# A change to a kernel

A Trainium2 kernel in raw Bass. Each change is traced through the code before it is run; then its result is given, and at the end why.

## The inputs

From the reference program:

~~~python
kernel_name = 'mk_early_fusion_d4_tok_img1024_r4_436ead'
~~~

The reference program's inputs, by name, type and shape:

~~~text
x: float32 [4, 1, 512, 256]
txt: float32 [4, 32, 256]
L0_tok_W_qkv: float32 [256, 768]
L0_tok_b_qkv: float32 [768]
L0_tok_W_out: float32 [256, 256]
L0_tok_b_out: float32 [256]
L0_tok_ln_gamma: float32 [256]
L0_tok_ln_beta: float32 [256]
L0_attn_Wqkv: float32 [768, 256]
L0_attn_Wout: float32 [256, 256]
L0_attn_alpha: float32 [16, 8]
L0_attn_beta: float32 [16, 8]
L0_ffn_t_emb: float32 [4, 256]
L0_ffn_sw1: float32 [256, 512]
L0_ffn_sb1: float32 [512]
L0_ffn_sw3: float32 [256, 512]
L0_ffn_sb3: float32 [512]
L0_ffn_sw2: float32 [512, 256]
L0_ffn_sb2: float32 [256]
L0_ffn_w1: float32 [8, 256, 256]
L0_ffn_b1: float32 [8, 256]
L0_ffn_w2: float32 [8, 256, 256]
L0_ffn_b2: float32 [8, 256]
L1_attn_Wq: float32 [256, 256]
L1_attn_Wk: float32 [256, 256]
L1_attn_Wv: float32 [256, 256]
L1_attn_Wo: float32 [256, 256]
L1_ffn_enc_w: float32 [256, 512]
L1_ffn_enc_b: float32 [512]
L1_ffn_s2c_w: float32 [512, 64]
L1_ffn_s2c_b: float32 [64]
L1_ffn_r_w1: float32 [64, 64]
L1_ffn_r_b1: float32 [64]
L1_ffn_r_w2: float32 [64, 8]
L1_ffn_r_b2: float32 [8]
L1_ffn_e_w1: float32 [8, 64, 256]
L1_ffn_e_b1: float32 [8, 256]
L1_ffn_e_w2: float32 [8, 256, 64]
L1_ffn_e_b2: float32 [8, 64]
L1_ffn_c2s_w: float32 [64, 512]
L1_ffn_c2s_b: float32 [512]
L1_ffn_dec_w: float32 [512, 256]
L1_ffn_dec_b: float32 [256]
L1_ffn_ln_g: float32 [256]
L1_ffn_ln_b: float32 [256]
L2_attn_Wq: float32 [256, 1024]
L2_attn_Wk: float32 [256, 1024]
L2_attn_Wv: float32 [256, 1024]
L2_attn_Wr: float32 [1024, 256]
L2_ffn_ln1_g: float32 [256]
L2_ffn_ln1_b: float32 [256]
L2_ffn_Wqkv: float32 [256, 768]
L2_ffn_bqkv: float32 [768]
L2_ffn_Wo: float32 [256, 256]
L2_ffn_bo: float32 [256]
L2_ffn_ln2_g: float32 [256]
L2_ffn_ln2_b: float32 [256]
L2_ffn_gate_w: float32 [256, 8]
L2_ffn_W1: float32 [8, 256, 1024]
L2_ffn_b1: float32 [8, 1024]
L2_ffn_W2: float32 [8, 1024, 256]
L2_ffn_b2: float32 [8, 256]
L2_ffn_rW1: float32 [256, 1024]
L2_ffn_rb1: float32 [1024]
L2_ffn_rW2: float32 [1024, 256]
L2_ffn_rb2: float32 [256]
L2_ffn_coef_w: float32 [256, 2]
L2_ffn_coef_b: float32 [2]
L3_attn_ln_g: float32 [256]
L3_attn_ln_b: float32 [256]
L3_attn_w_qkv: float32 [768, 256]
L3_attn_b_qkv: float32 [768]
L3_attn_w_ent: float32 [1, 256]
L3_attn_b_ent: float32 [1]
L3_attn_w_out: float32 [256, 256]
L3_attn_b_out: float32 [256]
L3_ffn_w12: float32 [8, 1024, 256]
L3_ffn_w3: float32 [8, 256, 512]
L3_ffn_gate_w: float32 [8, 256]
~~~

## The kernel

This version passes the check below. Parts that the changes do not touch are left out, as marked.

~~~python
import concourse.bass as bass
from concourse import mybir
from contextlib import ExitStack, contextmanager
F32 = mybir.dt.float32
BF16 = mybir.dt.bfloat16
F32R = mybir.dt.float32r
ALU = mybir.AluOpType
ACT = mybir.ActivationFunctionType
AX = mybir.AxisListType
P = 128
B = 4
S_IMG, S_TXT = 512, 32
T = S_IMG + S_TXT
D = 256
KC = D // P
NH = 16
HD = 16
HD2 = 64
E = 8
BANK = 512
VW = 32
# ... lines 22 to 40 left out
STACKS = {"k": (K_PARTS, PART_ROWS), "q": (Q_PARTS, P), "b": (BIAS_PARTS, P)}
CONSTS16 = [("ident", P), ("hard_q", P), ("hard_k", P), ("soft_q", P), ("soft_k", P)]
def columns(table):
    at, out = 0, {}
    for name, n in table:
        out[name] = (at, n)
        at += n
    return out, at
# ... lines 49 to 54 left out
def stage(nc, label):
    numbers = []
    with ExitStack() as scope:
        def sb(name, shape, dt):
            return scope.enter_context(nc.sbuf_tensor(f"{label}_{name}", shape, dt))
        def sem(name):
            s = scope.enter_context(nc.semaphore(f"{label}_{name}"))
            numbers.append(s.num)
            return s
# ... lines 64 to 68 left out
        self.eng, self.sem, self.n = eng, sem, 0
# ... lines 70 to 73 left out
def layer_norm(nc, env, label, src, dst, n, eps, gamma=None, beta=None, add_to=None,
               prefetch=()):
# ... lines 76 to 78 left out
    with stage(nc, label) as (block, sb, sem):
# ... lines 80 to 82 left out
        prefetched = sem("prefetched")
        if prefetch:
            @block.sync
            def _(sp):
                for to, of in prefetch:
                    sp.dma_start(to, of).then_inc(prefetched, 16)
                sp.wait_ge(prefetched, 16 * len(prefetch))
# ... lines 90 to 92 left out
        def _(pe):
            for i, (a, b) in enumerate(pieces):
                for c in range(KC):
                    mm = pe.matmul(ps[:, i, 0:half], env["c"]("mean"), src[:, c, a:b],
# ... lines 97 to 105 left out
        def _(act):
            act.preload_act_table_set("natural_log_exp_and_others")
            for i, (a, b) in enumerate(pieces):
                act.wait_ge(centered, i + 1)
                act.activation(square[:, :, a:b], dst[:, :, a:b], ACT.Square).then_inc(squared, 1)
# ... lines 111 to 116 left out
        def _(dve):
            chain = Chain(dve, step)
            for i, (a, b) in enumerate(pieces):
                dve.wait_ge(mean_ready, i + 1)
                for c in range(KC):
                    v = dve.tensor_tensor(dst[:, c, a:b], src[:, c, a:b], ps[:, i, 0:half], ALU.subtract)
                v.then_inc(centered, 1)
            for i, (a, b) in enumerate(pieces):
                dve.wait_ge(rstd_ready, i + 1)
                for c in range(KC):
                    chain(dve.tensor_tensor(dst[:, c, a:b], dst[:, c, a:b], rstd[:, i, :], ALU.mult))
                    if gamma:
                        chain(dve.tensor_scalar(dst[:, c, a:b], dst[:, c, a:b], vec(gamma, c), vec(beta, c),
                                                ALU.mult, ALU.add))
                    if add_to is not None:
                        chain(dve.tensor_tensor(add_to[:, c, a:b], add_to[:, c, a:b], dst[:, c, a:b], ALU.add))
def mixed(main, others):
    out, n = [], 0
    for k, step in enumerate(main):
        out.append(step)
        upto = len(others) * (k + 1) // len(main)
        out += others[n:upto]
        n = upto
    return out
def attention_order(wide, poly, bias, heads, nch, parts):
    groups = NH // heads
    def stacks(g, h):
        return [("stack", side, g, h) for side in "kq"]
    def maxima(g, h):
        return [] if poly else [("smax", g, h, t) for t in range(nch)]
# ... lines 147 to 149 left out
    def sums(g, t, part):
        last = t == nch - 1 and part == parts[t] - 1
        return [("av", g, t, part)] + ([("ocopy", g)] if last else [])
    steps = []
    if wide:
        values = [("value", t, w) for w in range(2) for t in range(nch)]
        steps += stacks(0, 0) + values[:1] + mixed(values[1:], maxima(0, 0) + stacks(1, 0)) + [("mrow", 0, 0)]
        before = None
        for g in range(groups):
            more = maxima(g + 1, 0) if g + 1 < groups else []
            for t in range(nch):
                steps.append(("prob", g, t, 0))
                if t == nch - 1 and g + 1 < groups:
# ... lines 163 to 165 left out
                    for part in range(parts[before[1]]):
                        steps += sums(*before, part)
                before = (g, t)
                share = (2, 1, 2, 0, 0)[t]
                steps += more[:share]
                more = more[share:]
        for part in range(parts[nch - 1]):
            steps += sums(*before, part)
    else:
# ... lines 175 to 182 stand in the diff
            probs = [("prob", g, t, h) for t in range(nch) for h in range(heads)]
            main = mixed(probs, ahead(g + 1) if g + 1 < groups else [])
            for s in main:
                steps.append(s)
                if s[0] != "prob":
                    continue
                _, _, t, h = s
                if t == 0 and h == 1:
                    steps += deferred
# ... lines 192 to 194 left out
                if t == 1 and h == 0 and g:
                    steps.append(("norm", g - 1))
                if h == heads - 1:
                    before = (g, t)
        for part in range(parts[nch - 1]):
            steps += sums(*before, part)
        steps.append(("norm", groups - 1))
    out, uses = [], 0
    for s in steps:
        if s is None:
            continue
        if s[0] not in ("av", "ocopy"):
            s, uses = (*s, uses), uses + 1
        out.append(s)
    return out
def attention(nc, env, label, x, n, wqkv, out, causal=False, poly=False, bias=False, wide=False,
              bq="zero", bk="zero", bv=None, gate=None, exp_scale=1.0, prefetch=()):
# ... lines 212 to 222 left out
    nch = len(toks)
# ... lines 224 to 238 left out
    steps = attention_order(wide, poly, bias, heads, nch, [len(q_pieces(t)) for t in range(nch)])
    with stage(nc, label) as (block, sb, sem):
        sides = () if wide else ("kqb" if bias else "kq")
        high = {s: sb(f"high_{s}", [P, KC, n], F32R) for s in sides}
        low = {s: sb(f"low_{s}", [P, KC, n], F32R) for s in sides}
# ... lines 244 to 247 left out
        value = sb("value", [P, nch, NH, HD2 if wide else VW], F32)
# ... lines 249 to 252 left out
        maxes = sb("maxes", [P, nch, heads], F32)
        mneg = sb("mneg", [P, nch, heads], F32)
        mrest = sb("mrest", [P, nch, heads], F32)
        mparts = [sb(f"mparts{i}", [P, nch, heads, 3], BF16) for i in range(2)]
        gates = sb("gates", [P, nch], F32)
        filled = [sem(f"filled{i}") for i in range(slots)]
        set_up, prefetched = sem("set_up"), sem("prefetched")
        high_ready, low_ready = {s: sem(f"high_ready_{s}") for s in sides}, {s: sem(f"low_ready_{s}") for s in sides}
# ... lines 261 to 268 left out
        last_reader = {("dense", s): low_ready[s] for s in sides}
        last_reader |= {("stack", "k"): k_stacked, ("stack", "q"): q_stacked, "value": values_read,
                        "smax": maxes_taken, "mrow": mrows_ready, "prob": exps_ready, "norm": logs_ready}
        kind_of = {step[-1]: tuple(step[:2]) if step[0] in ("dense", "stack") else step[0]
# ... lines 273 to 277 left out
        def mask_into(pe, use, pieces, t, mask):
            lo = toks[t][1]
            first = toks[t][0] + lo
            for i, a, b in pieces:
                u, v = max(a, first), min(b, first + P - lo)
                if u < v:
                    mm = pe.matmul(ps[:, bank(use, i), u - a:v - a], c16("ident"),
                                   mask[:, lo + u - first:lo + v - first],
                                   start=False, stop=True, skip_group_check=True)
            return mm
        if prefetch:
            @block.sync
            def _(sp):
                for dst, src in prefetch:
                    sp.dma_start(dst, src).then_inc(prefetched, 16)
                sp.wait_ge(prefetched, 16 * len(prefetch))
        @block.tensor
        def _(pe):
            for step in steps:
# ... lines 297 to 299 left out
                if kind == "dense":
                    _, side, mc, _ = step
                    for i, (a, b) in enumerate(halves):
                        if side == "b":
                            mm = pe.matmul(ps[:, bank(use, i), 0:b - a], env["alpha_beta"][0:24, mc * P:mc * P + P],
                                           c32("trig")[0:24, a:b], start=True, stop=True)
                            continue
                        off = (D if side == "k" else 0) + mc * P
# ... lines 308 to 311 left out
                elif kind == "value":
# ... lines 313 to 320 left out
                elif kind == "stack":
                    _, side, g, h, _ = step
                    head = g * heads + h
                    if not wide and head % 8 == 0:
                        pe.wait_ge(low_ready[side], head // 8 + 1)
                        if bias and side == "q":
                            pe.wait_ge(low_ready["b"], head // 8 + 1)
                    for i, (a, b) in enumerate(halves):
                        if wide:
                            off = (2 * NH * hd if side == "k" else 0) + 2 * head * hd
# ... lines 331 to 333 left out
                            continue
                        chain = [(side, 0, high), (side, 1, low)]
                        if bias and side == "q":
                            chain += [("b", 0, high), ("b", 1, low)]
                        for j, (s, no, part) in enumerate(chain):
                            pick = env["pick_parts"](s, no, head % 8)
# ... lines 340 to 393 left out
                elif kind == "av":
                    _, g, t, part = step
                    lo = toks[t][1]
                    block_no = g * nch + t
                    if part == 0:
                        if block_no == 0:
                            pe.wait_ge(values_ready if gate else values_read, nch * (2 if wide else 1))
# ... lines 401 to 405 left out
                    start, stop = t == 0, t == nch - 1
                    i, u, v = q_pieces(t)[part]
                    o = u - (cut if i else 0)
                    if wide:
                        for at, w in ((HD2 * (g % 2), value[lo:P, t, g, :]), (HD2 * (1 - g % 2), ones[lo:P, :])):
                            mm = pe.matmul(ps[at:at + HD2, sum_banks + i, o:o + v - u], w,
                                           prob[lo:P, block_no % 2, u:v], start=start, stop=stop,
                                           skip_group_check=True)
                    else:
                        for h in range(heads):
                            mm = pe.matmul(ps[VW * h:VW * h + VW, sum_banks + i, o:o + v - u],
                                           value[lo:P, t, g * heads + h, :],
# ... lines 418 to 429 left out
        def _(act):
            for step in steps:
                kind, use = step[0], step[-1]
                if kind == "dense":
                    _, side, mc, _ = step
                    act.wait_ge(filled[use % slots], use // slots + 1)
                    b = vec({"q": bq, "k": bk, "b": "zero"}[side], mc)
                    act.activation(two(high[side][:, mc, :]), both(use, 0, P, n // 2), ACT.Identity, bias=b)\
                        .then_inc(high_ready[side], 1)
                elif kind == "value" and gate:
# ... lines 440 to 444 left out
                elif kind == "stack":
                    _, side, g, h, _ = step
                    if wide:
                        act.wait_ge(filled[use % slots], use // slots + 1)
                        if side == "q":
                            act.activation(two(qst2[g % 2][0:hd, h, :]), both(use, 0, hd, n // 2), ACT.Copy)
                        dst, done = (kst, k_high) if side == "k" else (qst, q_high)
                        act.activation(two(dst[g % 2][:, h, :]), both(use, 0, P, n // 2), ACT.Copy).then_inc(done, 1)
                    elif side == "k":
                        act.wait_ge(filled[use % slots], use // slots + 1)
                        rows = HD2 if bias else PART_ROWS
                        act.activation(two(kst[g % 2][0:rows, h, :]), both(use, 0, rows, n // 2), ACT.Copy)\
                            .then_inc(k_stacked, 1)
                elif kind == "prob":
                    _, g, t, h, _ = step
                    lo = toks[t][1]
                    block_no = g * nch + t
# ... lines 462 to 466 left out
                    dst = prob[lo:P, (block_no % 2) * heads + h, :]
# ... lines 468 to 472 left out
                    if len(pieces) == 2 and pieces[0][2] - pieces[0][1] == pieces[1][2] - pieces[1][1]:
                        act.activation(two(dst[:, pieces[0][1]:n]), both(use, lo, P, pieces[0][2] - pieces[0][1]),
                                       func, **args).then_inc(exps_ready, 1)
                    else:
                        for i, u, v in pieces:
                            e = act.activation(dst[:, u:v], ps[lo:P, bank(use, i), 0:v - u], func, **args)
                        e.then_inc(exps_ready, 1)
                elif kind == "ocopy":
                    g = step[1]
                    act.wait_ge(probs_used, (g + 1) * nch)
                    k = sum_banks
                    if wide:
                        at, pair = HD2 * (g % 2), g // 2
                        if pair >= 2:
                            act.wait_ge(inv_ready, pair - 1)
                        act.activation(two(osum[at:at + HD2, pair % 2, :]),
                                       ps[HD2 - at:P - at, k:k + 2, 0:cut], ACT.Ln)
                        act.activation(two(out[at:at + HD2, pair, :]), ps[at:at + HD2, k:k + 2, 0:cut], ACT.Copy)\
# ... lines 491 to 496 left out
                        continue
                    if g >= 2:
                        act.wait_ge(normalised, g - 1)
                    if cut * 2 == n:
                        act.activation(two(osum[:, g % 2, :]), ps[:, k:k + 2, 0:cut], ACT.Copy).then_inc(sums_copied, 1)
                    else:
                        act.activation(osum[:, g % 2, 0:cut], ps[:, k, 0:cut], ACT.Copy)
                        act.activation(osum[:, g % 2, cut:n], ps[:, k + 1, 0:n - cut], ACT.Copy)\
                            .then_inc(sums_copied, 1)
                elif kind == "mrow":
# ... lines 507 to 510 left out
                    src = ps[:, b0:b0 + k, :].bitcast(BF16)
                    act.activation(qst2[g % 2][MAX_ROW:MAX_ROW + 3, h:h + k, :],
                                   src[MAX_ROW:MAX_ROW + 3, :, 0:n], ACT.Copy).then_inc(mrows_ready, 1)
# ... lines 514 to 523 left out
        def _(pool):
# ... lines 525 to 528 left out
            else:
                chain(pool.memset(value[:, :, :, :], 0.0))
                chain(pool.memset(value[:, :, :, HD:HD + 1], 1.0))
                pool.memset(maxes[:, :, :], 0.0).then_inc(set_up, 1)
                pool.wait_ge(set_up, 1)
            for i in range(2):
# ... lines 535 to 546 left out
                else:
                    continue
# ... lines 549 to 551 left out
            for step in steps:
                kind = step[0]
                if kind == "prob" and poly:
                    _, g, t, h, _ = step
                    a, lo = toks[t]
                    block_no = g * nch + t
# ... lines 558 to 563 left out
                elif kind == "norm":
                    g = step[1]
                    pool.wait_ge(inv_ready, g + 1)
                    if poly:
                        pool.wait_ge(masked, (g + 1) * nch * heads)
# ... lines 569 to 574 left out
        def _(dve):
            chain = Chain(dve, dve_step)
            for no, step in enumerate(steps):
                if no == next(k for k, s in enumerate(steps) if s[0] != "dense"):
                    dve.wait_ge(set_up, 1)
                kind, use = step[0], step[-1]
                if kind == "dense":
                    _, side, mc, _ = step
                    dve.wait_ge(high_ready[side], mc + 1)
                    dve.scalar_tensor_tensor(out=two(low[side][:, mc, :]), in0=both(use, 0, P, n // 2),
                                             scalar=vec({"q": bq, "k": bk, "b": "zero"}[side], mc),
                                             in1=two(high[side][:, mc, :].bitcast(F32)), op0=ALU.add,
                                             op1=ALU.subtract).then_inc(low_ready[side], 1)
                elif kind == "value":
# ... lines 589 to 592 left out
                    src = ps[lo:P, bank(use, 0), 0:nh * hd].rearrange("p (h d) -> p h d", h=nh)
                    dst = value[lo:P, t, w * nh:(w + 1) * nh, 0:hd]
                    if bv:
# ... lines 596 to 598 left out
                        v = dve.tensor_tensor(dst, src, bias_row, ALU.add)
                    else:
                        v = dve.tensor_copy(dst, src)
                    v.then_inc(values_read, 1)
                    if gate:
# ... lines 604 to 606 left out
                        dve.tensor_scalar(dst, dst, gates[lo:P, t:t + 1], None, ALU.mult).then_inc(values_ready, 1)
                elif kind == "stack" and wide:
                    _, side, g, h, _ = step
                    if side == "k":
                        dve.wait_ge(k_high, g + 1)
                        dve.tensor_tensor(two(kst2[g % 2][0:hd, h, :]), both(use, 0, hd, n // 2),
                                          two(kst[g % 2][0:hd, h, :].bitcast(F32)), ALU.subtract).then_inc(k_stacked, 1)
                    else:
                        dve.wait_ge(q_high, g + 1)
                        dve.tensor_tensor(two(qst[g % 2][hd:P, h, :]), both(use, hd, P, n // 2),
                                          two(qst[g % 2][hd:P, h, :].bitcast(F32)), ALU.subtract).then_inc(q_stacked, 1)
                elif kind == "stack" and step[1] == "q":
                    _, side, g, h, _ = step
# ... lines 620 to 622 left out
                elif kind == "smax":
# ... lines 624 to 628 left out
                    if t == nch - 1 and (wide or h % 2):
# ... lines 630 to 634 left out
                        chain(dve.tensor_tensor(r, m, out3[:, :, :, 0], ALU.subtract))
                        chain(dve.tensor_copy(out3[:, :, :, 1], r))
                        dve.tensor_tensor(out3[:, :, :, 2], r, out3[:, :, :, 1], ALU.subtract)\
                            .then_inc(mparts_ready, 1)
                elif kind == "prob" and poly:
                    _, g, t, h, _ = step
                    lo = toks[t][1]
                    block_no = g * nch + t
# ... lines 643 to 645 left out
def out_projection(nc, env, label, o, n, wo, res, dst, bo="zero", factor=None, parts=4):
    ps, vec = env["ps"], env["vec"]
    pieces = [(0, n // 2), (n // 2, n)]
    with stage(nc, label) as (block, sb, sem):
# ... lines 650 to 660 left out
        def _(dve):
            chain = Chain(dve, step)
            for mc in range(KC):
                dve.wait_ge(projected, mc + 1)
                src = ps[:, 2 * mc:2 * mc + 2, 0:n // 2]
                r = res[:, mc, 0:n].rearrange("p (i w) -> p i w", i=2)
                d = dst[:, mc, 0:n].rearrange("p (i w) -> p i w", i=2)
                if factor is None:
                    chain(dve.scalar_tensor_tensor(out=d, in0=src, scalar=vec(bo, mc), in1=r, op0=ALU.add, op1=ALU.add))
                else:
                    chain(dve.tensor_scalar(scaled[:, :, :], src, vec(bo, mc), factor, ALU.add, ALU.mult))
                    chain(dve.tensor_tensor(d, r, scaled[:, :, :], ALU.add))
def hash_ffn(nc, env, label, x, h, w):
# ... lines 674 to 678 left out
    steps = [(k, f) for f in range(fc) for k in "ab"] + [("c", mc) for mc in range(KC)]
    for e in range(E):
        steps.append(("u", e))
        if e:
            steps.append(("d", e - 1))
    steps.append(("d", E - 1))
# ... lines 685 to 687 left out
    with stage(nc, label) as (block, sb, sem):
        w1 = sb("w1", [P, E, KC, D], F32)
        w2 = sb("w2", [P, E, KC, D], F32)
        gated = sb("gated", [P, fc, n], F32)
# ... lines 692 to 696 left out
        w1_loaded = [sem(f"w1_loaded{e}") for e in range(E)]
# ... lines 698 to 700 left out
        def _(sp):
            for e in range(E):
                sp.dma_start(w1[:, e, :, :], w["f0_w1"][e].rearrange("(c p) n -> p c n", p=P)).then_inc(w1_loaded[e], 16)
                sp.dma_start(w2[:, e, :, :], w["f0_w2"][e].rearrange("(c p) n -> p c n", p=P)).then_inc(w2_loaded[e], 16)
        @block.tensor
        def _(pe):
            for use, (kind, k) in enumerate(steps):
# ... lines 708 to 716 left out
                elif kind == "c":
                    pe.wait_ge(gated_ready, fc)
                    for i, (a, b) in enumerate(pieces):
                        for f in range(fc):
                            mm = pe.matmul(ps[:, 2 * s + i, 0:half], w["f0_sw2"][:, f, k * P:k * P + P],
                                           gated[:, f, a:b], start=(f == 0), stop=(f == fc - 1))
                elif kind == "u":
                    pe.wait_ge(w1_loaded[k], 16)
                    for f in range(KC):
                        for c in range(KC):
                            mm = pe.matmul(ps[:, 2 * s + f, 0:2 * per].rearrange("p (r j) -> p r j", r=2),
                                           w1[:, k, c, f * P:f * P + P], mine(x, c, k),
# ... lines 729 to 738 left out
        def _(act):
            for use, (kind, k) in enumerate(steps):
# ... lines 741 to 747 left out
                elif kind == "u":
                    act.wait_ge(filled[s], use // slots + 1)
                    if k >= 2:
                        u2 = steps.index(("d", k - 2))
# ... lines 752 to 759 left out
        def _(dve):
            chain = Chain(dve, step)
            for use, (kind, k) in enumerate(steps):
                s = use % slots
                src = ps[:, 2 * s:2 * s + 2, 0:half]
                if kind == "b":
                    dve.wait_ge(filled[s], use // slots + 1)
                    dve.wait_ge(silu_ready, k + 1)
                    dve.scalar_tensor_tensor(out=gated[:, k, :].rearrange("p (i w) -> p i w", i=2), in0=src,
# ... lines 769 to 773 left out
                elif kind == "c":
                    dve.wait_ge(filled[s], use // slots + 1)
                    chain(dve.tensor_scalar(tmp[:, :].rearrange("p (i w) -> p i w", i=2), src, vec("f0_sb2", k), 0.5,
# ... lines 777 to 787 left out
def dense_layers(nc, env, label, layers):
# ... lines 789 to 791 left out
    steps = [(li, mc) for li, layer in enumerate(layers) for mc in range(layer[4])]
    with stage(nc, label) as (block, sb, sem):
# ... lines 794 to 796 left out
        def _(pe):
            for use, (li, mc) in enumerate(steps):
                src, rows, weight, m, _, _, _, _ = layers[li]
# ... lines 800 to 804 left out
                kcs = src.shape[1]
                for i in range(2):
                    for k in range(kcs):
                        mm = pe.matmul(ps[0:m, 2 * s + i, 0:half], weight[0:rows, k, mc * P:mc * P + m],
                                       src[0:rows, k, i * half:(i + 1) * half], start=(k == 0), stop=(k == kcs - 1))
                mm.then_inc(filled[s], 1)
        @block.scalar
        def _(act):
            for use, (li, mc) in enumerate(steps):
                _, _, _, m, _, dst, func, b = layers[li]
                s = use % slots
                act.wait_ge(filled[s], use // slots + 1)
                act.activation(dst[0:m, mc, :].rearrange("p (i w) -> p i w", i=2), ps[0:m, 2 * s:2 * s + 2, 0:half],
                               func, bias=vec(b, mc)[0:m]).then_inc(evacuated, 1)
def moe(nc, env, label, x, xrows, route_x, route_rows, route_w, route_b, top, w1, w2, hidden_chunks, outw, func,
        b1=None, b2=None, dense_expert=False, gated=False, finish=None,
        prefetch=()):
    ps, vec, c32, row = env["ps"], env["vec"], env["c"], env["row"]
    half = T // 2
    slots = 2
    toks = chunks(T)
    nt = len(toks)
    ne = E + (1 if dense_expert else 0)
    xk = x.shape[1]
    rk = route_x.shape[1]
    rw = E + (2 if dense_expert else 0)
# ... lines 831 to 843 stand in the diff
    with stage(nc, label) as (block, sb, sem):
        logits = sb("logits", [P, nt, rw], F32)
        names = ("left", "chosen", "first", "key", "weight", "pick1")
        left, chosen, first, key, weight, pick1 = [sb(k, [P, nt, E], F32) for k in names]
        top1, top2, mk, total, inv = [sb(k, [P, nt, 1], F32) for k in ("top1", "top2", "mk", "total", "inv")]
        cmax, csum, cinv = [sb(k, [P, nt, 1], F32) for k in ("cmax", "csum", "cinv")]
        coef = sb("coef", [P, nt, 2], F32)
        comb = sb("comb", [P, nt, 9], F32)
        comb_t = sb("comb_t", [9, T], F32)
        spread = sb("spread", [P, 2, T], F32)
        w1b = sb("w1b", [P, 2, xk, width], F32)
        w2_bufs = 1 if split else 2
        w2b = sb("w2b", [P, w2_bufs, hidden_chunks, outw], F32)
        hidden = sb("hidden", [P, hid_bufs, T], F32)
        if split:
            x_parts = [sb(f"x_{k}", [P, xk, T], F32R) for k in ("high", "low")]
            w1_parts = [sb(f"w1_{k}", [P, 2, xk, width], F32R) for k in ("high", "low")]
            w2_parts = [sb(f"w2_{k}", [P, 2, hidden_chunks, outw], F32R) for k in ("high", "low")]
            hidden_parts = [sb(f"hidden_{k}", [P, hid_bufs, T], F32R) for k in ("high", "low")]
        gate_act = sb("gate_act", [P, hid_bufs, T], F32) if gated else None
        w_route = sb("w_route", [P, rk, rw], F32)
        b2_rows = sb("b2_rows", [9, outw], F32) if b2 is not None else None
        filled = [sem(f"filled{i}") for i in range(slots)]
        logits_read, product_ready = sem("logits_read"), sem("product_ready")
        route_loaded, b2_loaded, prefetched = sem("route_loaded"), sem("b2_loaded"), sem("prefetched")
        w1_loaded = [sem(f"w1_loaded{i}") for i in range(2)]
        w2_loaded = [sem(f"w2_loaded{i}") for i in range(2)]
        chain_sem, logits_ready, exp_ready, diff_ready, comb_ready, comb_t_ready = map(
            sem, ("chain", "logits_ready", "exp_ready", "diff_ready", "comb_ready", "comb_t_ready"))
        cleared, spread_ready, act_ready, hidden_ready, expert_up, down_done, acc_ready, out_step = map(
            sem, ("cleared", "spread_ready", "act_ready", "hidden_ready", "expert_up", "down_done", "acc_ready",
# ... lines 875 to 896 stand in the diff
                    .then_inc(w2_loaded[e % 2], 16)
            if prefetch:
                sp.wait_ge(prefetched, 16 * len(prefetch))
        def last_read(use):
            kind, e, f = steps[use]
            no = e * hidden_chunks + f
            return {"logit": (logits_read, 1), "turn": (comb_t_ready, 2), "spread": (spread_ready, e + 1),
                    "up": (act_ready, no + 1), "up2": (product_ready, no + 1)}[kind]
        if split:
            @block.gpsimd
            def _(pool):
                chain = Chain(pool, pool_step)
# ... lines 909 to 914 stand in the diff
                        high, low = parts[0][:, e % 2, :, :], parts[1][:, e % 2, :, :]
                        raw = raw[:, e % raw.shape[1], :, :]
                        chain(pool.tensor_copy(high, raw))
                        pool.tensor_tensor(low, raw, high.bitcast(F32), ALU.subtract).then_inc(done, 1)
        def products(w, x):
            return ((w[0], x[0]), (w[0], x[1]), (w[1], x[0]))
        @block.tensor
        def _(pe):
            def down(e, f):
                pe.wait_ge(hidden_ready, e * hidden_chunks + f + 1)
                if f == 0 and split:
# ... lines 926 to 928 left out
                no = e * hidden_chunks + f
                last = no == ne * hidden_chunks - 1 and b2 is None
                for mc in range(mcs):
                    for i in range(2):
                        if split:
                            for j, (w, hid) in enumerate(products(w2_parts, hidden_parts)):
                                mm = pe.matmul(acc(mc, i), w[:, e % 2, f, mc * P:mc * P + om],
                                               hid[:, no % hid_bufs, i * half:(i + 1) * half],
                                               start=(no == 0 and j == 0), stop=(last and j == 2))
                            continue
                        mm = pe.matmul(acc(mc, i), w2b[:, e % 2, f, mc * P:mc * P + om],
                                       hidden[:, no % hid_bufs, i * half:(i + 1) * half], start=(no == 0), stop=last)
                mm.then_inc(down_done, 1)
            pending = []
            for use, (kind, e, f) in enumerate(steps):
# ... lines 944 to 946 left out
                if kind == "logit":
# ... lines 948 to 953 left out
                elif kind == "turn":
                    pe.wait_ge(comb_ready, 1)
                    for t, (a, rows) in enumerate(toks):
                        i = a // BANK
                        mm = pe.transpose(ps[0:9, 2 * s + i, a - i * BANK:a - i * BANK + rows], comb[0:rows, t, :],
                                          c32("ident")[0:rows, 0:rows])
                elif kind == "spread":
                    if e == 0:
                        pe.wait_ge(comb_t_ready, 2)
                    for i in range(2):
                        mm = pe.matmul(ps[:, 2 * s + i, 0:half], c32("pick")[0:9, e * P:e * P + P],
# ... lines 965 to 971 stand in the diff
                        pe.wait_ge(w1_loaded[e % 2], 16 * (e // 2 + 1))
                    off = (hidden_chunks * P if kind == "up2" else 0) + f * P
                    for i in range(2):
                        for k in range(xk):
                            if split:
                                for j, (w, xp) in enumerate(products(w1_parts, x_parts)):
                                    mm = pe.matmul(ps[:, 2 * s + i, 0:half], w[:, e % 2, k, off:off + P],
                                                   xp[:, k, i * half:(i + 1) * half], start=(k == 0 and j == 0),
                                                   stop=(k == xk - 1 and j == 2))
                                continue
                            mm = pe.matmul(ps[:, 2 * s + i, 0:half], w1b[0:xrows, e % 2, k, off:off + P],
                                           x[0:xrows, k, i * half:(i + 1) * half], start=(k == 0), stop=(k == xk - 1))
# ... lines 984 to 990 stand in the diff
            if b2 is not None:
                pe.wait_ge(b2_loaded, 16)
                for mc in range(mcs):
                    for i in range(2):
                        mm = pe.matmul(acc(mc, i), b2_rows[0:ne, mc * P:mc * P + om],
                                       comb_t[0:ne, i * half:(i + 1) * half], start=False, stop=True)
                mm.then_inc(acc_ready, 1)
            else:
                pe.wait_ge(down_done, ne * hidden_chunks)
                pe.sem_inc(acc_ready, 1)
        @block.scalar
        def _(act):
            def high_part(no):
                act.wait_ge(weighted, no + 1)
                if no >= hid_bufs:
# ... lines 1006 to 1013 stand in the diff
                a = act.activation(coef[:, :, :], coef[:, :, :], ACT.Exp)
            a.then_inc(exp_ready, 1)
            for use, (kind, e, f) in enumerate(steps):
                s = use % slots
                no = e * hidden_chunks + f
                src = ps[:, 2 * s:2 * s + 2, 0:half]
                if kind == "turn":
                    act.wait_ge(filled[s], use // slots + 1)
                    act.activation(comb_t[:, 0:BANK], ps[0:9, 2 * s, :], ACT.Copy).then_inc(comb_t_ready, 1)
                    act.activation(comb_t[:, BANK:T], ps[0:9, 2 * s + 1, 0:T - BANK], ACT.Copy).then_inc(comb_t_ready, 1)
                elif kind == "spread":
                    act.wait_ge(filled[s], use // slots + 1)
                    if e >= 2:
                        act.wait_ge(hidden_ready, (e - 1) * hidden_chunks)
                    act.activation(spread[:, e % 2, :].rearrange("p (i w) -> p i w", i=2), src, ACT.Copy)\
                        .then_inc(spread_ready, 1)
                elif kind == "up":
                    act.wait_ge(filled[s], use // slots + 1)
                    if no >= hid_bufs and split:
                        act.wait_ge(hidden_ready, no - hid_bufs + 1)
                    elif no >= hid_bufs:
                        act.wait_ge(down_done, no - hid_bufs + 1)
# ... lines 1036 to 1045 stand in the diff
            def low_part(no):
                dve.wait_ge(high_ready, no + 1)
                b = no % hid_bufs
                dve.tensor_tensor(hidden_parts[1][:, b, :], hidden[:, b, :], hidden_parts[0][:, b, :].bitcast(F32),
                                  ALU.subtract).then_inc(hidden_ready, 1)
            def over_experts(t):
                return t[:, :, 0:1].to_broadcast([P, nt, E])
            chain(dve.memset(logits[:, :, :], 0.0))
            chain(dve.memset(comb[:, :, :], 0.0))
            dve.wait_ge(filled[0], 1)
# ... lines 1056 to 1063 left out
                    chain(dve.tensor_tensor(logits[:, t, off:off + nb], logits[:, t, off:off + nb], bias_row, ALU.add))
            lg = logits[:, :, 0:E]
            chain(dve.tensor_reduce(top1[:, :, :], lg, op=ALU.max, axis=AX.X))
            chain(dve.tensor_tensor(left[:, :, :], lg, over_experts(top1), ALU.subtract))
            if dense_expert:
                lc = logits[:, :, E:E + 2]
                chain(dve.tensor_reduce(cmax[:, :, :], lc, op=ALU.max, axis=AX.X))
                chain(dve.tensor_tensor(coef[:, :, :], lc, cmax[:, :, 0:1].to_broadcast([P, nt, 2]), ALU.subtract))
            dve.sem_inc(diff_ready, 1)
            if split:
# ... lines 1074 to 1079 stand in the diff
                    chain(dve.tensor_tensor(key[:, t, :], key[:, t, :], row("falling"), ALU.mult))
                chain(dve.tensor_reduce(mk[:, :, :], key[:, :, :], op=ALU.max, axis=AX.X))
                chain(dve.tensor_tensor(dst, key[:, :, :], over_experts(mk), ALU.is_equal))
            pick_first(pick1[:, :, :], lg, top1)
            if top == 2:
                chain(dve.scalar_tensor_tensor(out=chosen[:, :, :], in0=pick1[:, :, :], scalar=-1e30, in1=lg,
                                               op0=ALU.mult, op1=ALU.add))
                chain(dve.tensor_reduce(top2[:, :, :], chosen[:, :, :], op=ALU.max, axis=AX.X))
                pick_first(first[:, :, :], chosen[:, :, :], top2)
                chain(dve.tensor_tensor(pick1[:, :, :], pick1[:, :, :], first[:, :, :], ALU.add))
# ... lines 1090 to 1097 left out
                chain(dve.reciprocal(inv[:, :, :], total[:, :, :]))
                chain(dve.tensor_reduce(csum[:, :, :], coef[:, :, :], op=ALU.add, axis=AX.X))
                chain(dve.reciprocal(cinv[:, :, :], csum[:, :, :]))
                chain(dve.tensor_tensor(coef[:, :, :], coef[:, :, :], cinv[:, :, 0:1].to_broadcast([P, nt, 2]), ALU.mult))
                chain(dve.tensor_tensor(inv[:, :, :], inv[:, :, :], coef[:, :, 0:1], ALU.mult))
                chain(dve.tensor_tensor(comb[:, :, 0:E], pick1[:, :, :], over_experts(inv), ALU.mult))
                chain(dve.tensor_copy(comb[:, :, E:E + 1], coef[:, :, 1:2]))
            dve.sem_inc(comb_ready, 1)
            for use, (kind, e, f) in enumerate(steps):
                s = use % slots
                no = e * hidden_chunks + f
                if kind != ("up2" if gated else "up"):
                    continue
                if f == 0:
                    dve.wait_ge(spread_ready, e + 1)
                buf = hidden[:, no % hid_bufs, :]
                weights = spread[:, e % 2, :]
                dve.wait_ge(act_ready, no + 1)
                if gated:
                    g = gate_act[:, no % hid_bufs, :]
                    dve.wait_ge(filled[s], use // slots + 1)
                    if no >= hid_bufs and not split:
                        dve.wait_ge(down_done, no - hid_bufs + 1)
                    dve.tensor_tensor(buf.rearrange("p (i w) -> p i w", i=2), ps[:, 2 * s:2 * s + 2, 0:half],
                                      g.rearrange("p (i w) -> p i w", i=2), ALU.mult).then_inc(product_ready, 1)
                    dve.wait_ge(product_ready, no + 1)
                if not split:
                    dve.tensor_tensor(buf, buf, weights, ALU.mult).then_inc(hidden_ready, 1)
                    continue
                dve.tensor_tensor(buf, buf, weights, ALU.mult).then_inc(weighted, 1)
                if no:
                    low_part(no - 1)
            if split:
                low_part(ne * hidden_chunks - 1)
            dve.wait_ge(acc_ready, 1)
            for mc in range(mcs):
                src = ps[0:om, 4 + 2 * mc:6 + 2 * mc, 0:half]
                finish(dve, chain, mc, src)
def build(nc, a):
# ... lines 1137 to 1140 left out
    with ExitStack() as scope:
        def sb(name, shape, dt=F32):
            return scope.enter_context(nc.sbuf_tensor(name, shape, dt))
        ps = scope.enter_context(nc.psum_tensor("banks", [P, 8, BANK], F32))
# ... lines 1145 to 1160 left out
        def pick_parts(side, part, head):
            return stacks[side][:, part, head, :]
# ... lines 1163 to 1167 left out
        with stage(nc, "load") as (block, sb2, sem):
# ... lines 1169 to 1171 left out
            raw = {k: sb2(f"raw_{k}", [P, 2, 8, w], F32) for k, (_, w) in STACKS.items()}
# ... lines 1173 to 1175 left out
            def _(sp):
                for k, t in raw.items():
                    sp.dma_start(t[:, :, :, :], a[f"stack_{k}"]).then_inc(stacks_loaded, 16)
                for dst, src in loads:
                    sp.dma_start(dst, src).then_inc(loaded, 16)
                sp.wait_ge(loaded, 16 * len(loads))
            @block.vector
            def _(dve):
                dve.wait_ge(stacks_loaded, 16 * len(raw))
                for k, t in raw.items():
                    dve.tensor_copy(stacks[k][:, :, :, :], t[:, :, :, :]).then_inc(rounded, 1)
        with nc.Fori(0, B) as b:
            with stage(nc, "input") as (block, _, sem):
                loaded = sem("loaded")
                @block.sync
                def _(sp):
                    sp.dma_start(h[:, :, 0:S_IMG], a["x"][b]).then_inc(loaded, 16)
                    sp.dma_start(h[:, :, S_IMG:T], a["txt"][b]).then_inc(loaded, 16)
                    sp.wait_ge(loaded, 32)
            def small_attention(label, x, n, res, dst, bo="zero", factor=None, gamma=None, **kw):
# ... lines 1196 to 1198 left out
                out_projection(nc, env, f"{label}_out", o, n, wo[k], res, dst, bo=bo, factor=factor)
            with ExitStack() as scope2:
                small_attention("tok", h, S_IMG, h, h, bo="tok_bo", bq="tok_bq", bk="tok_bk", bv="tok_bv",
                                exp_scale=HD ** -0.5, prefetch=weights("a0"))
            layer_norm(nc, env, "ln_tok", h, h, S_IMG, "eps5", "tok_g", "tok_b")
            layer_norm(nc, env, "ln_a0", h, xa, T, "eps5")
            with ExitStack() as scope2:
                small_attention("a0", xa, T, h, h, causal=True, bias=True, exp_scale=HD ** -0.5,
                                prefetch=weights("a1"))
            with ExitStack() as scope2:
                f0 = {k: scope2.enter_context(nc.sbuf_tensor(f"{k}_sb", list(a[k].shape), F32))
                      for k in ("f0_sw1", "f0_sw3", "f0_sw2")}
                layer_norm(nc, env, "ln_f0", h, xa, T, "eps5",
                           prefetch=[(t[:, :, :], a[k]) for k, t in f0.items()])
                hash_ffn(nc, env, "f0", xa, h, {**f0, "f0_w1": a["f0_w1"], "f0_w2": a["f0_w2"]})
            layer_norm(nc, env, "ln_a1", h, xa, T, "eps5")
            with ExitStack() as scope2:
                small_attention("a1", xa, T, h, h, causal=True, poly=True, exp_scale=HD ** -0.5,
                                prefetch=weights("a2"))
            with ExitStack() as scope2:
# ... lines 1219 to 1224 left out
                layer_norm(nc, env, "ln_f1", h, xa, T, "eps5",
                           prefetch=[(t[:, :, :], a[k]) for k, t in f1.items()])
# ... lines 1227 to 1230 left out
                def keep(dve, chain, mc, src):
                    chain(dve.tensor_copy(moe_out[:, 0, :].rearrange("p (i w) -> p i w", i=2), src))
# ... lines 1233 to 1238 left out
            with ExitStack() as scope2:
                o = scope2.enter_context(nc.sbuf_tensor("w2_o", [P, NH // 2, T], F32))
                wr = scope2.enter_context(nc.sbuf_tensor("w2_r_sb", list(a["w2_r"].shape), F32))
                w = scope2.enter_context(nc.sbuf_tensor("w2_qkv_sb", list(a["w2_qkv"].shape), F32))
                layer_norm(nc, env, "ln_w2", h, xa, T, "eps5",
                           prefetch=[(w[:, c, :], a["w2_qkv"][:, c, :]) for c in range(KC)])
                attention(nc, env, "w2", xa, T, w, o, causal=True, wide=True, exp_scale=HD2 ** -0.5,
                          prefetch=[(wr[:, :, :], a["w2_r"])])
# ... lines 1247 to 1249 left out
            with ExitStack() as scope2:
                small_attention("a2", xb, T, xa, xa, bo="a2_bo", bq="a2_bq", bk="a2_bk", bv="a2_bv",
                                exp_scale=HD ** -0.5, prefetch=weights("a3"))
            layer_norm(nc, env, "ln_f2", xa, xb, T, "eps5", "a2_g2", "a2_b2")
            def add_both(dve, chain, mc, src):
# ... lines 1255 to 1257 left out
                chain(dve.tensor_tensor(d, d, src, ALU.add))
# ... lines 1259 to 1266 left out
            def add_one(dve, chain, mc, src):
                d = h[:, mc, :].rearrange("p (i w) -> p i w", i=2)
                chain(dve.tensor_tensor(d, d, src, ALU.add))
            moe(nc, env, "m3", xa, P, xa, P, a["f3_route"], None, 2, a["f3_w1"], a["f3_w2"], 4, D, ACT.Silu,
                gated=True, finish=add_one, prefetch=weights("tok"))
            with stage(nc, "output") as (block, _, sem):
                stored = sem("stored")
                @block.sync
                def _(sp):
                    sp.dma_start(a["out"][b], h[:, :, :]).then_inc(stored, 16)
                    sp.wait_ge(stored, 16)
def kernel(**inputs):
# ... lines 1279 to 1335 left out
    for at, part in TRIG_PARTS:
        trig_k[at:at + HD] = (key_high, keys - key_high)[part]
# ... lines 1338 to 1347 left out
    for side, (order, width) in STACKS.items():
        stacks[side] = np.zeros((P, 2, 8, width), f32)
        for at, part in order:
            for head in range(8):
                for d in range(HD):
                    stacks[side][head * HD + d, part, head, at + d] = 1
# ... lines 1354 to 1406 left out
~~~

## The check

Each version is built for the chip and then run in the instruction-level simulator with its race detector on. The run must end, and the outputs must be finite and agree with the reference within bounds. A version can fail by a data race, a semaphore race, a deadlock, NaN or inf, wrong values, a read of memory that it has not written, or a refusal by the build. The simulator fills memory that was never written with NaN and refuses most reads of bytes that still belong to an earlier tile.

## Change 1, to the kernel above

~~~diff
--- before.py
+++ after.py
@@ -175,8 +175,8 @@
         sides = "kqb" if bias else "kq"
         steps += [("dense", side, 0) for side in sides]
         first = ahead(0)
-        steps += first[:4]
-        steps += mixed(first[4:], [("value", t, 0) for t in range(nch)] + [("dense", side, 1) for side in sides])
+        steps += [("value", t, 0) for t in range(2)] + first[:4]
+        steps += mixed(first[4:], [("value", t, 0) for t in range(2, nch)] + [("dense", side, 1) for side in sides])
         deferred = [] if poly else [("mrow", 0, 2)]
         before, norm = None, None
         for g in range(groups):
@@ -831,13 +831,21 @@
     width = hidden_chunks * (2 if gated else 1) * P
     mcs = -(-outw // P)
     om = min(outw, P)
-    steps = [("logit", 0, 0), ("turn", 0, 0)]
+    early = 1 if gated else min(3, hidden_chunks)
+    steps = [("logit", 0, 0)]
     for e in range(ne):
-        steps.append(("spread", e, 0))
         for f in range(hidden_chunks):
+            if e == 0 and f == early:
+                steps += [("turn", 0, 0), ("spread", 0, 0)]
+            if e and f == 0:
+                steps.append(("spread", e, 0))
             steps.append(("up", e, f))
             if gated:
                 steps.append(("up2", e, f))
+    if early == hidden_chunks:
+        at = 1 + early
+        steps[at:at] = [("turn", 0, 0), ("spread", 0, 0)]
+    routed = steps.index(("spread", 0, 0))
     hid_bufs = 4
     split = xrows == P
     lag = 2 if split else 1
@@ -875,22 +883,27 @@
                   "out_step"))
         x_high_ready, x_split, weighted, high_ready = map(sem, ("x_high_ready", "x_split", "weighted", "high_ready"))
         pool_step, w1_split, w2_split = sem("pool_step"), sem("w1_split"), sem("w2_split")
+        w1_high_ready, w1_first_split = sem("w1_high_ready"), sem("w1_first_split")
         acc = lambda mc, i: ps[0:om, 4 + 2 * mc + i, 0:half]
         @block.sync
         def _(sp):
+            if split:
+                sp.dma_start(w1b[:, 0, :, :], w1[0].rearrange("(c p) n -> p c n", p=P)).then_inc(w1_loaded[0], 16)
             sp.dma_start(w_route[0:route_rows, :, :], route_w.rearrange("(c p) n -> p c n", p=route_rows))\
                 .then_inc(route_loaded, 16)
             if b2 is not None:
                 sp.dma_start(b2_rows[0:ne, :], b2).then_inc(b2_loaded, 16)
-            for dst, src in prefetch:
-                sp.dma_start(dst, src).then_inc(prefetched, 16)
             for e in range(ne):
+                if e == 2:
+                    for dst, src in prefetch:
+                        sp.dma_start(dst, src).then_inc(prefetched, 16)
                 if e >= 2 and split:
-                    sp.wait_ge(w1_split, e - 1)
+                    sp.wait_ge(*((w1_first_split, 1) if e == 2 else (w1_split, e - 2)))
                 elif e >= 2:
                     sp.wait_ge(down_done, (e - 1) * hidden_chunks)
-                sp.dma_start(w1b[0:xrows, e % 2, :, :], w1[e].rearrange("(c p) n -> p c n", p=xrows))\
-                    .then_inc(w1_loaded[e % 2], 16)
+                if e or not split:
+                    sp.dma_start(w1b[0:xrows, e % 2, :, :], w1[e].rearrange("(c p) n -> p c n", p=xrows))\
+                        .then_inc(w1_loaded[e % 2], 16)
                 if e and split:
                     sp.wait_ge(w2_split, e)
                 sp.dma_start(w2b[:, e % w2_bufs, :, :], w2[e].rearrange("(c p) n -> p c n", p=P))\
@@ -909,6 +922,8 @@
                 for e in range(ne):
                     for raw, parts, loaded, done in ((w1b, w1_parts, w1_loaded, w1_split),
                                                      (w2b, w2_parts, w2_loaded, w2_split)):
+                        if e == 0 and raw is w1b:
+                            continue
                         pool.wait_ge(loaded[e % 2], 16 * (e // 2 + 1))
                         if e >= 2:
                             pool.wait_ge(down_done, (e - 1) * hidden_chunks)
@@ -965,7 +980,7 @@
                                        comb_t[:, i * half:(i + 1) * half], start=True, stop=True)
                 else:
                     if f == 0 and kind == "up" and split:
-                        pe.wait_ge(w1_split, e + 1)
+                        pe.wait_ge(*((w1_split, e) if e else (w1_first_split, 1)))
                         if e == 0:
                             pe.wait_ge(x_split, 1)
                     elif f == 0 and kind == "up":
@@ -984,7 +999,7 @@
                 mm.then_inc(filled[s], 1)
                 if kind == ("up2" if gated else "up"):
                     pending.append((e, f))
-                    if len(pending) > lag:
+                    while len(pending) > lag and use > routed:
                         down(*pending.pop(0))
             while pending:
                 down(*pending.pop(0))
@@ -1006,8 +1021,11 @@
                     act.wait_ge(down_done, no - hid_bufs + 1)
                 act.activation(hidden_parts[0][:, no % hid_bufs, :], hidden[:, no % hid_bufs, :], ACT.Copy)\
                     .then_inc(high_ready, 1)
+            whole = []
             if split:
                 act.activation(x_parts[0][:, :, :], x[:, :, :], ACT.Copy).then_inc(x_high_ready, 1)
+                act.wait_ge(w1_loaded[0], 16)
+                act.activation(w1_parts[0][:, 0, :, :], w1b[:, 0, :, :], ACT.Copy).then_inc(w1_high_ready, 1)
             act.wait_ge(diff_ready, 1)
             a = act.activation(weight[:, :, :], left[:, :, :], ACT.Exp)
             if dense_expert:
@@ -1036,10 +1054,12 @@
                     dst = (gate_act if gated else hidden)[:, no % hid_bufs, :]
                     args = {} if b1 is None else {"bias": vec(b1, no)}
                     act.activation(dst.rearrange("p (i w) -> p i w", i=2), src, func, **args).then_inc(act_ready, 1)
-                    if split and no:
-                        high_part(no - 1)
-            if split:
-                high_part(ne * hidden_chunks - 1)
+                    if split:
+                        whole.append(no)
+                        while len(whole) > 1 and use > routed:
+                            high_part(whole.pop(0))
+            for no in whole:
+                high_part(no)
         @block.vector
         def _(dve):
             chain = Chain(dve, chain_sem)
@@ -1074,6 +1094,9 @@
                 dve.wait_ge(x_high_ready, 1)
                 dve.tensor_tensor(x_parts[1][:, :, :], x[:, :, :], x_parts[0][:, :, :].bitcast(F32), ALU.subtract)\
                     .then_inc(x_split, 1)
+                dve.wait_ge(w1_high_ready, 1)
+                dve.tensor_tensor(w1_parts[1][:, 0, :, :], w1b[:, 0, :, :], w1_parts[0][:, 0, :, :].bitcast(F32),
+                                  ALU.subtract).then_inc(w1_first_split, 1)
             def pick_first(dst, of, best):
                 chain(dve.tensor_tensor(key[:, :, :], of, over_experts(best), ALU.is_equal))
                 for t in range(nt):
~~~

### Trace

1. The diff, hunk by hunk.
 - `attention_order`, narrow branch: two `("value", t, 0)` steps move ahead of `first[:4]`; the rest are mixed with `first[4:]`. This touches the order of PSUM slot uses, `value` and `set_up`.
 - `moe` steps: `early` up steps (with up2 when gated) go before `turn` and `spread` of expert 0; `routed` is the index of that spread.
 - Semaphores and DMA: `w1_high_ready` and `w1_first_split` are added; w1 of expert 0 loads first if `split`; prefetch moves to `e == 2`; the w1 refill waits change.
 - Pool: the w1 split for expert 0 is skipped.
 - PE: the wait before up becomes `(w1_split, e)` or `(w1_first_split, 1)`.
 - PE: `down` is held until `use > routed`.
 - ACT: high half of w1 for expert 0.
 - ACT: `high_part` is held in `whole`.
 - DVE: low half of w1 for expert 0.

2. Attention: can a value step touch `value` before Pool's memset? DVE waits `set_up` at the first step that is not dense. That step is now value 0, so the wait stands before the first write of `value` by DVE. The queues all walk the same `steps`, and `out.append` numbers uses after ordering, so slot numbers and `last_reader` follow the new order. `values[0:2]` plus `range(2, nch)` gives each t once (nch 4 for 512 tokens and 5 for 544, at 128 a chunk). The values need x and wqkv, not the dense result. The gate lines and the slot-wait lines are left out. Nothing printed makes a value wait on a later stack, so no cycle shows here.

3. w1 loading with `split`. Expert 0 goes to `w1b` slot 0, `w1_loaded[0]` reaches 16, and the later `if e or not split` stops a second load. ACT waits for 16, copies to `w1_parts[0][:, 0]` and increments `w1_high_ready`; DVE waits for that, writes `w1_parts[1][:, 0]` and increments `w1_first_split`. PE waits `w1_first_split` 1 before up(0,0). Does the refill for e = 2 overwrite a live slot 0? It waits `w1_first_split` 1, raised by DVE after ACT's copy had completed, so both readers are done. For e = 3 it waits `w1_split` 1, which is Pool's first w1 increment, for expert 1: slot 1. PE for e = 1 waits `w1_split` 1, and for e = 2 it waits 2. The counts agree with the skipped expert. The second load to `w1_loaded[0]` can only start after the first reached its full 16, so the DMA sharing the Trainium skill warns of does not arise.

4. New operands: ACT Copy of SBUF F32 into an F32R tile, and DVE `tensor_tensor` on SBUF tiles, both starting at partition 0. Both kinds of engine reach SBUF, and the two DVE inputs start in the same quadrant, so the cross-quadrant case is not met. Does the DVE wait for `w1_high_ready` block ACT? ACT raises it before waiting `diff_ready`, and DVE raises `diff_ready` before its own wait. No cycle.

5. Ungated moe, `early = min(3, hidden_chunks)`. With hidden_chunks at least 4 the uses are logit 0, up 1, up 2, up 3, turn 4, spread 5, up 6. With `slots = 2`, use 3 depends on use 1, turn on use 2 and spread on use 3, all of kind up, whose `last_read` is `(act_ready, no + 1)`. ACT raises `act_ready` for no 0 to 2 without any routing result, as `no >= hid_bufs` is false for 4 buffers. So spread runs and DVE's `spread_ready` wait is met. At use 6, `routed = 5`, pending holds 4 entries; with lag 1, downs 0, 1 and 2 run, with lag 2, downs 0 and 1. ACT at no = 3 drains `whole` from 4 to 1 in the split case, each waiting for `weighted`, which DVE gives in turn; `low_part(0)` waits `high_ready` 1, which ACT gives. At no = 4 ACT waits for `hidden_ready` 1 or `down_done` 1, both attainable. In the branch where `early == hidden_chunks`, the insert at `1 + early` lies before the spread of expert 1. This path closes.

6. Gated moe: `moe(nc, env, "m3", xa, P, xa, P, ... 4, D, ACT.Silu, gated=True, ...)`, so `split` is true, hidden_chunks 4 and `early` 1. Steps: logit use 0; up(0,0) use 1; up2(0,0) use 2; turn use 3; spread(0) use 4; up(0,1) use 5; `routed = 4`. Slots by `use % slots`: 0, 1, 0, 1, 0. Spread at use 4 therefore writes banks 0 and 1, which use 2, up2(0,0), filled.

7. Who frees slot 0 for spread? `last_read(2)` gives `"up2": (product_ready, no + 1)`, hence `product_ready` 1. The PE lines that apply it, 944 to 946, are left out; `last_read` is defined for that slot wait and its table names exactly these readers. So PE at spread waits for DVE's first product.

8. Does DVE produce it without spread? Its loop skips all kinds but up2. At up2(0,0), f is 0, and the first line is `if f == 0: dve.wait_ge(spread_ready, e + 1)`, so `spread_ready` 1. Only after that stand `dve.wait_ge(act_ready, no + 1)`, the wait on `filled[s]` and the `tensor_tensor` with `.then_inc(product_ready, 1)`. These lines are printed without a gap and the diff does not move them. `spread_ready` is raised only by ACT's `kind == "spread"` copy, after `filled[0]` reaches `4 // 2 + 1` = 3, which spread's last PE matmul gives.

9. The cycle: PE spread waits `product_ready` 1; DVE waits `spread_ready` 1 before that product; ACT waits `filled[0]` 3 from PE spread. No other increment of `product_ready` or `spread_ready` exists among the printed lines. Could turn relieve it? Turn is use 3 on slot 1 and needs only `act_ready` 1 and `comb_ready` 1; it completes and ACT raises `comb_t_ready` to 2, which spread also waits for, but that does not raise `product_ready`. In the old order spread(0) was use 2 and up2(0,0) use 4, so spread needed only the logits read, and the cycle did not exist.

10. Remaining places. `high_part` in m3 waits for `weighted`, which is downstream of the same product. Prefetch at e = 2 waits on nothing new; the w1 load of e = 2 after it waits on `w1_first_split`, which does arrive. The two added semaphores per moe stage are few against the 256 on the core, of which some are reserved. None of these breaks the cycle.

11. Weighing: attention, the w1 split and the ungated order close on printed lines. The gated order in m3 leaves PE, ACT and DVE each waiting on the next on every schedule. Only the omitted slot wait could differ, and without it spread would overwrite banks that DVE has not read. The forecast is a hang in the first trip of m3.

Verdict before the run: it deadlocks (chance of passing: 3 in 100).

### Result

The version deadlocked.

~~~text
DeadlockException: Deadlock detected!
simulate(): machine quiescent with 15 timeline(s) still parked — deadlock:
  Core 0: DVE waits for ACT, ACT waits for PE, PE waits for DVE.
  The program has branches, so an instruction said to be still to come may never run.
  Core 0: DVE is stuck at I-17791 (EventSemaphore, just before ker
~~~

## Trying a fix

Step 9 found it: the message's DVE, ACT, PE ring is `spread_ready` 1, `filled[0]` 3, `product_ready` 1; the cut text names no semaphore. Only the weighting reads `spread`, so its wait belongs after the product; this keeps the early steps. Ungated slots free through `act_ready`, without this slip.

~~~diff
--- before.py
+++ after.py
@@ -1132,6 +1132,4 @@
                 if kind != ("up2" if gated else "up"):
                     continue
-                if f == 0:
-                    dve.wait_ge(spread_ready, e + 1)
                 buf = hidden[:, no % hid_bufs, :]
                 weights = spread[:, e % 2, :]
@@ -1145,4 +1143,6 @@
                                       g.rearrange("p (i w) -> p i w", i=2), ALU.mult).then_inc(product_ready, 1)
                     dve.wait_ge(product_ready, no + 1)
+                if f == 0:
+                    dve.wait_ge(spread_ready, e + 1)
                 if not split:
                     dve.tensor_tensor(buf, buf, weights, ALU.mult).then_inc(hidden_ready, 1)
~~~

At up2(0,0) DVE needs only `act_ready` 1 and `filled[0]` 2, so `product_ready` 1 frees the banks and spread can run. The weighting still waits for `spread_ready`. Starting the product earlier for later experts is safe for `hidden`: `low_part(no - 4)` has already waited for ACT's read. No count or space changes. The remaining risk is a fault in omitted lines, or one after the old stop, hidden by the hang. Chance of passing: 86 in 100.

The patched version passed the check.

The pass confirms that the ring is gone; the patched version was not run on a chip. The patch cures the fault: every increment stays, and the multiply that reads `weights` still stands behind `spread_ready`. It adds no order and gives up none of the early steps. No other printed place needs the same mend. The attention order, the prefetch and the w1 split passed together with the rest, so no hunk is proven alone.

## Why change 1 failed

The rule comes from the code: a wait must not stand before the increment on which its own release depends. Before the change, spread of expert 0 was use 2, and its slot needed only the logits read; its other wait, `comb_t_ready` 2, does not depend on the product. That order let the early wait of DVE stand harmlessly.

These are real semaphore waits, so a chip would hang too (not run); the Trainium skill's page on debugging hangs lists unsatisfiable semaphore waits as a cause.

The trace in hindsight. The forecast of a hang was right, and steps 7 to 9 decided it; their counts hold on recounting.

Step 10 is false in "Prefetch at e = 2 waits on nothing new": with `split`, prefetch now stands behind `sp.wait_ge(w2_split, e)` at e = 1, so it needs `w2_split` 1. Pool raises that after expert 0's w2 split, so the finding is untouched.

Step 9 is too wide in "spread needed only the logits read": that is true of its slot alone, since spread(0) also waited for `comb_t_ready` 2. Step 5 is too wide in "without any routing result": ACT's loop stands behind `diff_ready`, which DVE raises from the logits. Neither wait needs the product, so the finding stands.

Step 7 rested on left-out PE lines; the result's PE-on-DVE wait and the pass of the patched version support it. Step 11's "first trip of m3" stays a guess, because another `moe` call is left out and the message names no label.

To carry over. When a change moves steps ahead of another in a shared slot rotation, recompute which step frees each slot, and check that the freeing engine does not first wait on the step that now needs the slot.
